# DLRM tower: embedding lookups, pairwise feature products and a three-layer MLP

A Trainium2 kernel in raw Bass, and a series of changes to it. Each change is traced through the code, then its result is given.

The kernel runs 512 samples in four tiles of 128. Seven embedding tables are picked by one-hot matmuls over a high and a low part of each table; the other 19 are gathered row by row into `emb` by Pool and transposed on the tensor engine. Four `ring` banks carry, per tile, eight groups of transposes and eight bunches of pair products, counted by `filled`, and by `emptied` when the vector and scalar engines copy them out. For the first three tiles the sync queue turns the staged products through `pairs_dram` into `z_round`; the last tile goes straight into `z_quad`. Semaphores alone order the engines, and the three layers of each tile but the last are interleaved with a later tile's transposes.

## The inputs

The reference program's inputs, by name, type and shape:

~~~text
r_dense_features: float32 [512, 128]
ids: int32 [512, 26]
tbl_0: float32 [125000, 128]
tbl_1: float32 [12500, 128]
tbl_2: float32 [12500, 128]
tbl_3: float32 [12500, 128]
tbl_4: float32 [1250, 128]
tbl_5: float32 [1250, 128]
tbl_6: float32 [1250, 128]
tbl_7: float32 [1250, 128]
tbl_8: float32 [1000, 128]
tbl_9: float32 [12500, 128]
tbl_10: float32 [1000, 128]
tbl_11: float32 [1000, 128]
tbl_12: float32 [1000, 128]
tbl_13: float32 [1250, 128]
tbl_14: float32 [12500, 128]
tbl_15: float32 [1250, 128]
tbl_16: float32 [1000, 128]
tbl_17: float32 [1250, 128]
tbl_18: float32 [1250, 128]
tbl_19: float32 [12500, 128]
tbl_20: float32 [12500, 128]
tbl_21: float32 [12500, 128]
tbl_22: float32 [1000, 128]
tbl_23: float32 [1000, 128]
tbl_24: float32 [1000, 128]
tbl_25: float32 [1000, 128]
W_top1: float32 [607, 512]
b_top1: float32 [512]
W_top2: float32 [512, 256]
b_top2: float32 [256]
W_top3: float32 [256, 1]
~~~

## The kernel

This version passes the check below.

~~~python
import concourse.bass as bass
from concourse import mybir
from contextlib import ExitStack
BATCH = 512
DIM = 128
TABLES = 26
FEATS = TABLES + 1
ROWS = 128
TILES = BATCH // ROWS
HID1, HID2 = 512, 256
PAIRS = FEATS * (FEATS - 1) // 2
TABLE_BUFS = 3
PICKED = [8, 10, 11, 12, 16, 22, 23]
PICKS = len(PICKED)
PICK_VOCAB = 1000
PICK_CHUNKS = 8
PICK_PARTS = PICK_VOCAB // PICK_CHUNKS
PIECES = 2
GATHERED = [i for i in range(TABLES) if i not in PICKED]
FIXED = 1 + PICKS
SLOTS = [0] + [i + 1 for i in PICKED] + [i + 1 for i in GATHERED]
RING = 4
GROUP_SIZES = [4, 3, 3, 3, 2, 2, 1, 1]
GROUPS = [range(sum(GROUP_SIZES[:g]), sum(GROUP_SIZES[:g + 1])) for g in range(len(GROUP_SIZES))]
BUNCH = 16
BUNCHES = ROWS // BUNCH
USES = len(GROUPS) + BUNCHES
assert sum(GROUP_SIZES) == len(GATHERED) and USES % RING == 0 and len(GROUPS) % RING == 0
WD_AT = 2
EARLY, LATE = range(0, 4), range(4, 8)
GROUPS_AFTER_PICK = [(), (0,), (1,), (2,), (3,4), (5,), (6, 7)]
SPAN = (FEATS - 1) // 2
ROUND_CHUNKS = 3
ROUND_COLS = FEATS // ROUND_CHUNKS
ROUND_ROWS = ROUND_COLS * SPAN
PITCH = FEATS + SPAN
assert FEATS % 2 and ROUND_CHUNKS * ROUND_COLS == FEATS
STAGE_PARTS = [(0, SPAN + 1, 0, SPAN, 0), (SPAN + 1, FEATS, 1, FEATS - 1, SPAN + 1), (0, SPAN, SPAN + 1, FEATS, FEATS)]
QUADS, QUAD = 4, 32
PAIR_ROWS = FEATS - 1
QUAD_CHUNKS = -(-PAIR_ROWS // QUADS)
H1_TILES = HID1 // 128
H2_TILES = HID2 // 128
def dlrm_tower(nc, dense_t, ids, ids_picked, tables, w_dense, w_round, w_quad, b1, w2, b2, w3, pairs_dram, out):
    fp32 = mybir.dt.float32
    fp32r = mybir.dt.float32r
    i32 = mybir.dt.int32
    ALU = mybir.AluOpType
    ACT = mybir.ActivationFunctionType
    ctx = ExitStack()
    with ctx:
        def sb(name, shape, dt=fp32):
            return ctx.enter_context(nc.sbuf_tensor(name, shape, dt))
        def bank(name):
            return ctx.enter_context(nc.psum_tensor(name, [128, 512], fp32))
        def sem(name):
            return ctx.enter_context(nc.semaphore(name))
        idx = sb("idx", [ROWS, TILES, TABLES], i32)
        emb = sb("emb", [ROWS, 2, len(GATHERED), DIM])
        fixedT = sb("fixedT", [DIM, FIXED, BATCH])
        embT = sb("embT", [DIM, ROWS, FEATS])
        pick_ids = sb("pick_ids", [PICK_PARTS, PICKS, BATCH], i32)
        vocab = sb("vocab", [PICK_PARTS, PICK_CHUNKS])
        one_hot = [sb(f"one_hot{b}", [PICK_PARTS, PICK_CHUNKS, BATCH], fp32r) for b in range(2)]
        table = sb("table", [PICK_PARTS, TABLE_BUFS, PICK_CHUNKS * DIM])
        high = [sb(f"high{b}", [PICK_PARTS, PICK_CHUNKS * DIM], fp32r) for b in range(2)]
        low = [sb(f"low{b}", [PICK_PARTS, PICK_CHUNKS * DIM], fp32r) for b in range(2)]
        stage = sb("stage", [FEATS, FEATS, ROWS])
        z_round = sb("z_round", [ROUND_ROWS, TILES - 1, ROUND_CHUNKS, ROWS])
        z_quad = sb("z_quad", [128, QUAD_CHUNKS, ROWS])
        h1 = sb("h1", [128, H1_TILES, ROWS])
        h2 = sb("h2", [128, H2_TILES, ROWS])
        y = sb("y", [1, BATCH])
        wd_in2 = sb("wd_in2", [DIM, 2, HID1])
        wd_sb = sb("wd_sb", [DIM, HID1])
        w_round_sb = sb("w_round_sb", [ROUND_ROWS, ROUND_CHUNKS, HID1])
        w_quad_sb = sb("w_quad_sb", [128, QUAD_CHUNKS, HID1])
        w2_sb = sb("w2_sb", [128, H1_TILES, HID2])
        w3_sb = sb("w3_sb", [128, H2_TILES])
        b1_sb = sb("b1_sb", [128, H1_TILES])
        b2_sb = sb("b2_sb", [128, H2_TILES])
        ident = sb("ident", [128, 128])
        ring = [bank(f"ring{b}") for b in range(RING)]
        ps_h1 = [bank(f"ps_h1{b}") for b in range(2)]
        ps_h2 = [bank(f"ps_h2{m}") for m in range(H2_TILES)]
        ps_y = ps_h2[0][0:1, ROWS:2 * ROWS]
        ps_pick = ps_h2
        idx0_in = sem("idx0_in")
        idx_in = sem("idx_in")
        dense_in = sem("dense_in")
        pick_ids_in = [sem(f"pick_ids_in{i}") for i in range(PICKS)]
        table_in = [sem(f"table_in{i}") for i in range(PICKS)]
        gathered = [[sem(f"gathered{b}_{g}") for g in range(len(GROUPS))] for b in range(2)]
        wd_in = sem("wd_in")
        w_round_in = sem("w_round_in")
        w_quad_in = sem("w_quad_in")
        w2_in = sem("w2_in")
        b1_in = sem("b1_in")
        b2_in = sem("b2_in")
        w3_in = sem("w3_in")
        ident_clear = sem("ident_clear")
        ident_ready = sem("ident_ready")
        vocab_ready = sem("vocab_ready")
        z_clear = sem("z_clear")
        wd_ready = sem("wd_ready")
        high_ready = sem("high_ready")
        low_ready = sem("low_ready")
        one_hot_ready = sem("one_hot_ready")
        picked = sem("picked")
        pick_out = sem("pick_out")
        pairs_out = sem("pairs_out")
        pairs_in = sem("pairs_in")
        fixed_placed = sem("fixed_placed")
        first_placed = sem("first_placed")
        filled = sem("filled")
        emptied = [sem(f"emptied{b}") for b in range(RING)]
        h1_sum = sem("h1_sum")
        h1_ready = [sem(f"h1_ready{b}") for b in range(2)]
        h2_sum = sem("h2_sum")
        h2_ready = [sem(f"h2_ready{k}") for k in range(H2_TILES)]
        y_sum = sem("y_sum")
        y_ready = sem("y_ready")
        out_done = sem("out_done")
        block = ctx.enter_context(nc.Block())
        def group_use(t, g):
            return t * USES + g
        def bunch_use(t, i):
            return t * USES + len(GROUPS) + i
        def copy_group(eng, copy, t, g):
            eng.wait_ge(filled, group_use(t, g) + 1)
            k = len(GROUPS[g])
            src = ring[g % RING][:, 0:k * ROWS].rearrange("p (f s) -> p s f", f=k)
            first = FIXED + GROUPS[g][0]
            copy(embT[:, :, first:first + k], src).then_inc(emptied[g % RING], 1)
        def stage_bunch(eng, copy, t, i):
            eng.wait_ge(filled, bunch_use(t, i) + 1)
            src = ring[i % RING][0:FEATS, 0:BUNCH * FEATS].rearrange("p (s g) -> p g s", g=FEATS)
            copy(stage[:, :, i * BUNCH:(i + 1) * BUNCH], src).then_inc(emptied[i % RING], 1)
        def place_bunch(eng, copy, i):
            eng.wait_ge(filled, bunch_use(TILES - 1, i) + 1)
            src = ring[i % RING][0:PAIR_ROWS, 0:BUNCH * FEATS].rearrange("p (s g) -> p g s", g=FEATS)
            for j in range(QUADS):
                cols = src[:, 1 + j::QUADS, :]
                last = copy(z_quad[QUAD * j:QUAD * j + PAIR_ROWS, 0:cols.shape[1], i * BUNCH:(i + 1) * BUNCH], cols)
            last.then_inc(emptied[i % RING], 1)
        @block.sync
        def _(sp):
            ids_v = ids.rearrange("(t p) f -> p t f", p=ROWS)
            sp.dma_start(idx[:, 0, :], ids_v[:, 0, :]).then_inc(idx0_in, 16)
            sp.dma_start(fixedT[:, 0, :], dense_t).then_inc(dense_in, 16)
            for i in range(1, PICKS):
                if i >= 2:
                    sp.wait_ge(high_ready, i - 1)
                if i >= TABLE_BUFS:
                    sp.wait_ge(low_ready, i - TABLE_BUFS + 1)
                if i == WD_AT:
                    sp.dma_start(idx[:, 1:TILES, :], ids_v[:, 1:TILES, :]).then_inc(idx_in, 16)
                    sp.dma_start(wd_in2[:, :, :], w_dense).then_inc(wd_in, 16)
                sp.dma_start(pick_ids[:, i, :], ids_picked[i:i + 1, :].to_broadcast([PICK_PARTS, BATCH])
                             ).then_inc(pick_ids_in[i], 16)
                sp.dma_start(table[:, i % TABLE_BUFS, :], tables[PICKED[i]].rearrange("(p c) d -> p (c d)", c=PICK_CHUNKS)
                             ).then_inc(table_in[i], 16)
            sp.wait_ge(high_ready, PICKS - 1)
            sp.dma_start(b1_sb[:, :], b1).then_inc(b1_in, 16)
            sp.dma_start(b2_sb[:, :], b2).then_inc(b2_in, 16)
            sp.dma_start(w3_sb[:, :], w3).then_inc(w3_in, 16)
            sp.dma_start(w_round_sb[:, :, :], w_round).then_inc(w_round_in, 16)
            sp.dma_start(w2_sb[:, :, :], w2.rearrange("(k p) n -> p k n", p=128)).then_inc(w2_in, 16)
            def turn_pairs(t):
                for b in range(RING):
                    sp.wait_ge(emptied[b], (t + 1) * (USES // RING))
                for f, f_end, g, g_end, row in STAGE_PARTS:
                    to = pairs_dram[t, 0:FEATS * PITCH, :].rearrange("(g f) s -> f g s", f=PITCH)
                    sp.dma_start(to[row:row + f_end - f, g:g_end, :], stage[f:f_end, g:g_end, :]).then_inc(pairs_out, 16)
                sp.wait_ge(pairs_out, (t + 1) * (16 * len(STAGE_PARTS)))
                turned = pairs_dram[t, :, :].rearrange("(g r) s -> g r s", r=PITCH + 1)
                if t:
                    sp.wait_ge(pairs_in, t * (16 * ROUND_CHUNKS))
                for c in range(ROUND_CHUNKS):
                    sp.dma_start(z_round[:, t, c, :], turned[c * ROUND_COLS:(c + 1) * ROUND_COLS, 1:SPAN + 1, :]
                                 ).then_inc(pairs_in, 16)
            turn_pairs(0)
            sp.dma_start(w_quad_sb[:, :, :], w_quad).then_inc(w_quad_in, 16)
            for t in range(1, TILES - 1):
                turn_pairs(t)
            sp.wait_ge(y_ready, TILES)
            sp.dma_start(out.rearrange("b o -> o b"), y[:, :]).then_inc(out_done, 16)
            sp.wait_ge(out_done, 16)
        @block.gpsimd
        def _(pool):
            nc.gpsimd.memset(ident[:, :], 0.0).then_inc(ident_clear, 1)
            nc.gpsimd.iota(vocab[:, :], [[1, PICK_CHUNKS]], base=0, channel_multiplier=PICK_CHUNKS,
                           allow_small_or_imprecise_dtypes=True).then_inc(vocab_ready, 1)
            pool.wait_ge(ident_clear, 1)
            nc.gpsimd.affine_select(out=ident[:, :], in_=ident[:, :], compare_op=ALU.not_equal, fill=1.0,
                                    base=0, pattern=[[-1, 128]], channel_multiplier=1).then_inc(ident_ready, 1)
            nc.gpsimd.memset(z_quad[:, :, :], 0.0).then_inc(z_clear, 1)
            pool.wait_ge(idx0_in, 16)
            for t in range(TILES):
                if t == 1:
                    pool.wait_ge(idx_in, 16)
                for g, feats in enumerate(GROUPS):
                    if t >= 2:
                        pool.wait_ge(filled, group_use(t - 2, g) + 1)
                    for k in feats:
                        i = GATHERED[k]
                        pool.indirect_dma_start(emb[:, t % 2, k, :], None, tables[i],
                                                bass.IndirectOffsetOnAxis(idx[:, t, i:i + 1], 0)
                                                ).then_inc(gathered[t % 2][g], 16)
        @block.tensor
        def _(pe):
            def transpose_group(t, g):
                pe.wait_ge(gathered[t % 2][g], (t // 2 + 1) * (16 * len(GROUPS[g])))
                if t or g >= RING:
                    pe.wait_ge(emptied[g % RING], t * (USES // RING) + g // RING)
                for n, k in enumerate(GROUPS[g]):
                    last = nc.tensor.transpose(ring[g % RING][:, n * ROWS:(n + 1) * ROWS], emb[:, t % 2, k, :], ident[:, :])
                last.then_inc(filled, 1)
            def pick_table(i):
                pe.wait_ge(high_ready, i + 1)
                if i >= 2:
                    pe.wait_ge(pick_out, i - 1)
                for n, part in enumerate((high[i % 2], low[i % 2])):
                    if n:
                        pe.wait_ge(low_ready, i + 1)
                    for c in range(PICK_CHUNKS):
                        if n == 0:
                            pe.wait_ge(one_hot_ready, i * PICK_CHUNKS + c + 1)
                        last = nc.tensor.matmul(ps_pick[i % 2][:, :], part[:, c * DIM:(c + 1) * DIM],
                                                one_hot[i % 2][:, c, :], start=(c == 0 and n == 0),
                                                stop=(c == PICK_CHUNKS - 1 and n == 1))
                last.then_inc(picked, 1)
            def pair_products(t):
                pe.wait_ge(fixed_placed, t + 1)
                pe.wait_ge(first_placed, 1)
                for b in range(RING):
                    pe.wait_ge(emptied[b], bunch_use(t, b) // RING if isinstance(t, int)
                               else t * (USES // RING) + len(GROUPS) // RING)
                for i in range(BUNCHES):
                    if i >= RING:
                        pe.wait_ge(emptied[i % RING], t * (USES // RING) + (len(GROUPS) + i) // RING)
                    for n in range(BUNCH):
                        s = i * BUNCH + n
                        last = nc.tensor.matmul(ring[i % RING][0:FEATS, n * FEATS:(n + 1) * FEATS],
                                                embT[:, s, :], embT[:, s, :], start=True, stop=True)
                    last.then_inc(filled, 1)
            def h1_out(n):
                return ps_h1[n // 2][:, (n % 2) * ROWS:(n % 2 + 1) * ROWS]
            def layer1(t):
                pe.wait_ge(wd_ready, 1)
                pe.wait_ge(w_round_in, 16)
                for n in range(H1_TILES):
                    nc.tensor.matmul(h1_out(n), wd_sb[:, n * 128:(n + 1) * 128], fixedT[:, 0, bass.ds(t * ROWS, ROWS)],
                                     start=(n % 2 == 0), stop=False, skip_group_check=True)
                    if n == 0:
                        pe.wait_ge(pairs_in, (t + 1) * (16 * ROUND_CHUNKS))
                    for c in range(ROUND_CHUNKS):
                        last = nc.tensor.matmul(h1_out(n), w_round_sb[:, c, n * 128:(n + 1) * 128],
                                                z_round[:, t, c, :], start=False,
                                                stop=(c == ROUND_CHUNKS - 1), skip_group_check=True)
                    if n % 2:
                        last.then_inc(h1_sum, 1)
            def last_layer1_dense():
                for n in range(H1_TILES):
                    nc.tensor.matmul(h1_out(n), wd_sb[:, n * 128:(n + 1) * 128], fixedT[:, 0, (TILES - 1) * ROWS:],
                                     start=(n % 2 == 0), stop=False, skip_group_check=True)
            def last_layer1_pairs():
                pe.wait_ge(w_quad_in, 16)
                for b in range(RING):
                    pe.wait_ge(emptied[b], TILES * (USES // RING))
                for n in range(H1_TILES):
                    for q in range(QUAD_CHUNKS):
                        last = nc.tensor.matmul(h1_out(n), w_quad_sb[:, q, n * 128:(n + 1) * 128], z_quad[:, q, :],
                                                start=False, stop=(q == QUAD_CHUNKS - 1), skip_group_check=True)
                    if n % 2:
                        last.then_inc(h1_sum, 1)
            def layer2(t):
                pe.wait_ge(w2_in, 16)
                for b in range(2):
                    pe.wait_ge(h1_ready[b], t + 1)
                    for m in range(H2_TILES):
                        for k in (2 * b, 2 * b + 1):
                            last = nc.tensor.matmul(ps_h2[m][:, 0:ROWS], w2_sb[:, k, m * 128:(m + 1) * 128],
                                                    h1[:, k, :], start=(k == 0), stop=(k == H1_TILES - 1))
                        if b:
                            last.then_inc(h2_sum, 1)
            def layer3(t):
                pe.wait_ge(w3_in, 16)
                for k in range(H2_TILES):
                    pe.wait_ge(h2_ready[k], t + 1)
                    last = nc.tensor.matmul(ps_y, w3_sb[:, k:k + 1], h2[:, k, :],
                                            start=(k == 0), stop=(k == H2_TILES - 1))
                last.then_inc(y_sum, 1)
            pe.wait_ge(ident_ready, 1)
            for i in range(PICKS):
                pick_table(i)
                for g in GROUPS_AFTER_PICK[i]:
                    transpose_group(0, g)
            pair_products(0)
            for g in EARLY:
                transpose_group(1, g)
            for t in range(1, TILES - 1):
                for g in LATE:
                    transpose_group(t, g)
                pair_products(t)
                for g in EARLY[:1]:
                    transpose_group(t + 1, g)
                layer1(t - 1)
                for g in EARLY[1:2]:
                    transpose_group(t + 1, g)
                layer2(t - 1)
                for g in EARLY[2:]:
                    transpose_group(t + 1, g)
                layer3(t - 1)
            t = TILES - 1
            layer1(t - 1)
            transpose_group(t, LATE[0])
            layer2(t - 1)
            transpose_group(t, LATE[1])
            layer3(t - 1)
            last_layer1_dense()
            transpose_group(t, LATE[2])
            transpose_group(t, LATE[3])
            pair_products(t)
            last_layer1_pairs()
            layer2(t)
            layer3(t)
        @block.vector
        def _(dve):
            dve.wait_ge(vocab_ready, 1)
            for i in range(PICKS):
                if i == WD_AT + 1:
                    dve.wait_ge(wd_in, 16)
                    nc.vector.tensor_tensor(wd_sb[:, :], wd_in2[:, 0, :], wd_in2[:, 1, :],
                                            ALU.add).then_inc(wd_ready, 1)
                dve.wait_ge(pick_ids_in[i], 16)
                if i >= 2:
                    dve.wait_ge(picked, i - 1)
                for c in range(PICK_CHUNKS):
                    nc.vector.tensor_scalar(one_hot[i % 2][:, c, :], pick_ids[:, i, :], vocab[:, c:c + 1], None,
                                            ALU.is_equal).then_inc(one_hot_ready, 1)
                dve.wait_ge(high_ready, i + 1)
                nc.vector.tensor_tensor(low[i % 2][:, :], table[:, i % TABLE_BUFS, :], high[i % 2][:, :].bitcast(fp32),
                                        ALU.subtract).then_inc(low_ready, 1)
            dve.wait_ge(b1_in, 16)
            dve.wait_ge(b2_in, 16)
            def activate_h1(t):
                dve.wait_ge(h1_sum, t * 2 + 1)
                for n in (0, 1):
                    last = nc.vector.tensor_scalar(h1[:, n, :], ps_h1[0][:, n * ROWS:(n + 1) * ROWS],
                                                   b1_sb[:, n:n + 1], 0.0, ALU.add, ALU.max)
                last.then_inc(h1_ready[0], 1)
            def activate_h2(t):
                dve.wait_ge(h2_sum, t * H2_TILES + 1)
                nc.vector.tensor_scalar(h2[:, 0, :], ps_h2[0][:, 0:ROWS], b2_sb[:, 0:1], 0.0,
                                        ALU.add, ALU.max).then_inc(h2_ready[0], 1)
            def keep_y(t):
                dve.wait_ge(y_sum, t + 1)
                to = y[:, bass.ds(t * ROWS, ROWS)]
                nc.vector.tensor_copy(to, ps_y).then_inc(y_ready, 1)
            def stage_bunches(t):
                for i in range(0, BUNCHES, 2):
                    stage_bunch(dve, nc.vector.tensor_copy, t, i)
            def group(t, g):
                copy_group(dve, nc.vector.tensor_copy, t, g)
            stage_bunches(0)
            for g in EARLY[0::2]:
                group(1, g)
            for t in range(1, TILES - 1):
                for g in LATE[0::2]:
                    group(t, g)
                dve.wait_ge(pairs_out, t * (16 * len(STAGE_PARTS)))
                stage_bunches(t)
                group(t + 1, EARLY[0])
                activate_h1(t - 1)
                activate_h2(t - 1)
                group(t + 1, EARLY[2])
                keep_y(t - 1)
            t = TILES - 1
            activate_h1(t - 1)
            group(t, LATE[0])
            activate_h2(t - 1)
            keep_y(t - 1)
            group(t, LATE[2])
            dve.wait_ge(z_clear, 1)
            for i in range(0, BUNCHES, 2):
                place_bunch(dve, nc.vector.tensor_copy, i)
            activate_h1(t)
            activate_h2(t)
            keep_y(t)
        @block.scalar
        def _(act):
            act.dma_start(pick_ids[:, 0, :], ids_picked[0:1, :].to_broadcast([PICK_PARTS, BATCH])
                          ).then_inc(pick_ids_in[0], 16)
            act.dma_start(table[:, 0, :], tables[PICKED[0]].rearrange("(p c) d -> p (c d)", c=PICK_CHUNKS)
                          ).then_inc(table_in[0], 16)
            def copy_pick(i):
                act.wait_ge(picked, i + 1)
                nc.scalar.copy(fixedT[:, 1 + i, :], ps_pick[i % 2][:, :]).then_inc(pick_out, 1)
            for i in range(PICKS):
                act.wait_ge(table_in[i], 16)
                if i >= 2:
                    act.wait_ge(picked, i - 1)
                nc.scalar.copy(high[i % 2][:, :], table[:, i % TABLE_BUFS, :]).then_inc(high_ready, 1)
                if i >= 1:
                    copy_pick(i - 1)
                    for g in GROUPS_AFTER_PICK[i - 1]:
                        copy_group(act, nc.scalar.copy, 0, g)
            act.wait_ge(pick_out, PICKS - 1)
            act.wait_ge(dense_in, 16)
            nc.scalar.copy(embT[:, :, 0:PICKS], fixedT[:, 0:PICKS, 0:ROWS].rearrange("p f s -> p s f")
                           ).then_inc(first_placed, 1)
            act.wait_ge(picked, PICKS)
            nc.scalar.copy(embT[:, :, PICKS], ps_pick[(PICKS - 1) % 2][:, 0:ROWS]).then_inc(fixed_placed, 1)
            for g in GROUPS_AFTER_PICK[PICKS - 1]:
                copy_group(act, nc.scalar.copy, 0, g)
            copy_pick(PICKS - 1)
            act.wait_ge(pick_out, PICKS)
            act.wait_ge(b1_in, 16)
            act.wait_ge(b2_in, 16)
            def activate_h1(t):
                act.wait_ge(h1_sum, t * 2 + 2)
                for n in (2, 3):
                    last = nc.scalar.activation(h1[:, n, :], ps_h1[1][:, (n - 2) * ROWS:(n - 1) * ROWS],
                                                ACT.Relu, bias=b1_sb[:, n:n + 1])
                last.then_inc(h1_ready[1], 1)
            def activate_h2(t):
                act.wait_ge(h2_sum, t * H2_TILES + 2)
                nc.scalar.activation(h2[:, 1, :], ps_h2[1][:, 0:ROWS], ACT.Relu,
                                     bias=b2_sb[:, 1:2]).then_inc(h2_ready[1], 1)
            def stage_bunches(t):
                for i in range(1, BUNCHES, 2):
                    stage_bunch(act, nc.scalar.copy, t, i)
            def group(t, g):
                copy_group(act, nc.scalar.copy, t, g)
            def place_fixed(t):
                act.wait_ge(filled, group_use(t, 0) + 1)
                nc.scalar.copy(embT[:, :, 0:FIXED],
                               fixedT[:, :, bass.ds(t * ROWS, ROWS)].rearrange("p f s -> p s f")
                               ).then_inc(fixed_placed, 1)
            stage_bunches(0)
            place_fixed(1)
            for g in EARLY[1::2]:
                group(1, g)
            for t in range(1, TILES - 1):
                for g in LATE[1::2]:
                    group(t, g)
                act.wait_ge(pairs_out, t * (16 * len(STAGE_PARTS)))
                stage_bunches(t)
                place_fixed(t + 1)
                activate_h1(t - 1)
                group(t + 1, EARLY[1])
                activate_h2(t - 1)
                group(t + 1, EARLY[3])
            t = TILES - 1
            activate_h1(t - 1)
            group(t, LATE[1])
            activate_h2(t - 1)
            group(t, LATE[3])
            act.wait_ge(z_clear, 1)
            for i in range(1, BUNCHES, 2):
                place_bunch(act, nc.scalar.copy, i)
            activate_h1(t)
            activate_h2(t)
def lay_out(inputs):
    import numpy as np
    arrays = {"dense_t": np.asarray(inputs["r_dense_features"]).T, "ids": inputs["ids"]}
    arrays["ids_picked"] = np.asarray(inputs["ids"])[:, PICKED].T
    for i in range(TABLES):
        arrays[f"tbl_{i}"] = inputs[f"tbl_{i}"]
    w1 = np.asarray(inputs["W_top1"])
    arrays["w_dense"] = np.stack([w1[:DIM], w1[DIM + PAIRS:]], axis=1)
    w_round = np.zeros((ROUND_ROWS, ROUND_CHUNKS, HID1), w1.dtype)
    w_quad = np.zeros((128, QUAD_CHUNKS, HID1), w1.dtype)
    row = DIM
    for a in range(FEATS):
        for b in range(a + 1, FEATS):
            f, g = sorted((SLOTS.index(a), SLOTS.index(b)))
            q, j = divmod(g - 1, QUADS)
            w_quad[QUAD * j + f, q] = w1[row]
            d = g - f
            if d > SPAN:
                f, d = g, FEATS - d
            w_round[f % ROUND_COLS * SPAN + d - 1, f // ROUND_COLS] = w1[row]
            row += 1
    arrays["w_round"] = w_round
    arrays["w_quad"] = w_quad
    arrays["b1"] = np.asarray(inputs["b_top1"]).reshape(H1_TILES, 128).T
    arrays["w2"] = inputs["W_top2"]
    arrays["b2"] = np.asarray(inputs["b_top2"]).reshape(H2_TILES, 128).T
    arrays["w3"] = np.asarray(inputs["W_top3"]).reshape(H2_TILES, 128).T
    return {name: np.ascontiguousarray(a) for name, a in arrays.items()}
def kernel(**inputs):
    import concourse.bacc as _bacc
    from concourse import mybir as _mybir
    from concourse.bass_utils import run_bass_kernel_spmd as _run
    nc = _bacc.Bacc("TRN2", target_bir_lowering=False, num_devices=1)
    arrays = lay_out(inputs)
    ap = {name: nc.dram_tensor(f"in_{name}", a.shape, _mybir.dt.from_np(a.dtype), kind="ExternalInput").ap()
          for name, a in arrays.items()}
    out = nc.dram_tensor("out_y", (BATCH, 1), _mybir.dt.float32, kind="ExternalOutput").ap()
    pairs_dram = nc.dram_tensor("pairs_dram", (TILES - 1, FEATS * (PITCH + 1), ROWS), _mybir.dt.float32,
                                kind="Internal").ap()
    dlrm_tower(nc, ap["dense_t"], ap["ids"], ap["ids_picked"], [ap[f"tbl_{i}"] for i in range(TABLES)],
               ap["w_dense"], ap["w_round"], ap["w_quad"], ap["b1"], ap["w2"], ap["b2"], ap["w3"], pairs_dram, out)
    r = _run(nc, [{f"in_{name}": a for name, a in arrays.items()}], core_ids=[0])
    return r.results[0]["out_y"]
~~~

## The check

Each version is built for the chip and then run in the instruction-level simulator with its race detector on. The run must end, and the outputs must be finite and agree with the reference within bounds. A version can fail by a data race (a PSUM bank conflict among them), a semaphore race, a deadlock, NaN or inf, wrong values, a read of memory that it has not written, or a refusal by the build. The simulator fills memory that was never written with NaN and refuses most reads of bytes that still belong to an earlier tile.

## Change 1, to the kernel above

~~~diff
--- before.py
+++ after.py
@@ -15,6 +15,7 @@
 PICK_VOCAB = 1000
 PICK_CHUNKS = 8
 PICK_PARTS = PICK_VOCAB // PICK_CHUNKS
+DVE_CHUNKS = PICK_CHUNKS - 1
 PIECES = 2
 GATHERED = [i for i in range(TABLES) if i not in PICKED]
 FIXED = 1 + PICKS
@@ -61,6 +62,8 @@
         embT = sb("embT", [DIM, ROWS, FEATS])
         pick_ids = sb("pick_ids", [PICK_PARTS, PICKS, BATCH], i32)
         vocab = sb("vocab", [PICK_PARTS, PICK_CHUNKS])
+        vocab_last = sb("vocab_last", [PICK_PARTS, 1])
+        distance = sb("distance", [PICK_PARTS, BATCH])
         one_hot = [sb(f"one_hot{b}", [PICK_PARTS, PICK_CHUNKS, BATCH], fp32r) for b in range(2)]
         table = sb("table", [PICK_PARTS, TABLE_BUFS, PICK_CHUNKS * DIM])
         high = [sb(f"high{b}", [PICK_PARTS, PICK_CHUNKS * DIM], fp32r) for b in range(2)]
@@ -102,6 +105,8 @@
         ident_ready = sem("ident_ready")
         vocab_ready = sem("vocab_ready")
         z_clear = sem("z_clear")
+        distance_ready = sem("distance_ready")
+        act_hot_ready = sem("act_hot_ready")
         wd_ready = sem("wd_ready")
         high_ready = sem("high_ready")
         low_ready = sem("low_ready")
@@ -191,6 +196,8 @@
             nc.gpsimd.memset(ident[:, :], 0.0).then_inc(ident_clear, 1)
             nc.gpsimd.iota(vocab[:, :], [[1, PICK_CHUNKS]], base=0, channel_multiplier=PICK_CHUNKS,
                            allow_small_or_imprecise_dtypes=True).then_inc(vocab_ready, 1)
+            nc.gpsimd.iota(vocab_last[:, :], [[0, 1]], base=1 - PICK_CHUNKS, channel_multiplier=-PICK_CHUNKS,
+                           allow_small_or_imprecise_dtypes=True).then_inc(vocab_ready, 1)
             pool.wait_ge(ident_clear, 1)
             nc.gpsimd.affine_select(out=ident[:, :], in_=ident[:, :], compare_op=ALU.not_equal, fill=1.0,
                                     base=0, pattern=[[-1, 128]], channel_multiplier=1).then_inc(ident_ready, 1)
@@ -225,7 +232,10 @@
                         pe.wait_ge(low_ready, i + 1)
                     for c in range(PICK_CHUNKS):
                         if n == 0:
-                            pe.wait_ge(one_hot_ready, i * PICK_CHUNKS + c + 1)
+                            if c < DVE_CHUNKS:
+                                pe.wait_ge(one_hot_ready, i * DVE_CHUNKS + c + 1)
+                            else:
+                                pe.wait_ge(act_hot_ready, i + 1)
                         last = nc.tensor.matmul(ps_pick[i % 2][:, :], part[:, c * DIM:(c + 1) * DIM],
                                                 one_hot[i % 2][:, c, :], start=(c == 0 and n == 0),
                                                 stop=(c == PICK_CHUNKS - 1 and n == 1))
@@ -314,14 +324,12 @@
                 layer3(t - 1)
             t = TILES - 1
             layer1(t - 1)
-            transpose_group(t, LATE[0])
+            for g in LATE:
+                transpose_group(t, g)
             layer2(t - 1)
-            transpose_group(t, LATE[1])
+            pair_products(t)
             layer3(t - 1)
             last_layer1_dense()
-            transpose_group(t, LATE[2])
-            transpose_group(t, LATE[3])
-            pair_products(t)
             last_layer1_pairs()
             layer2(t)
             layer3(t)
@@ -329,19 +337,17 @@
         def _(dve):
             dve.wait_ge(vocab_ready, 1)
             for i in range(PICKS):
-                if i == WD_AT + 1:
-                    dve.wait_ge(wd_in, 16)
-                    nc.vector.tensor_tensor(wd_sb[:, :], wd_in2[:, 0, :], wd_in2[:, 1, :],
-                                            ALU.add).then_inc(wd_ready, 1)
                 dve.wait_ge(pick_ids_in[i], 16)
                 if i >= 2:
                     dve.wait_ge(picked, i - 1)
-                for c in range(PICK_CHUNKS):
+                for c in range(DVE_CHUNKS):
                     nc.vector.tensor_scalar(one_hot[i % 2][:, c, :], pick_ids[:, i, :], vocab[:, c:c + 1], None,
                                             ALU.is_equal).then_inc(one_hot_ready, 1)
                 dve.wait_ge(high_ready, i + 1)
                 nc.vector.tensor_tensor(low[i % 2][:, :], table[:, i % TABLE_BUFS, :], high[i % 2][:, :].bitcast(fp32),
                                         ALU.subtract).then_inc(low_ready, 1)
+            dve.wait_ge(wd_in, 16)
+            nc.vector.tensor_tensor(wd_sb[:, :], wd_in2[:, 0, :], wd_in2[:, 1, :], ALU.add).then_inc(wd_ready, 1)
             dve.wait_ge(b1_in, 16)
             dve.wait_ge(b2_in, 16)
             def activate_h1(t):
@@ -379,12 +385,12 @@
             t = TILES - 1
             activate_h1(t - 1)
             group(t, LATE[0])
+            group(t, LATE[2])
             activate_h2(t - 1)
-            keep_y(t - 1)
-            group(t, LATE[2])
             dve.wait_ge(z_clear, 1)
             for i in range(0, BUNCHES, 2):
                 place_bunch(dve, nc.vector.tensor_copy, i)
+            keep_y(t - 1)
             activate_h1(t)
             activate_h2(t)
             keep_y(t)
@@ -402,6 +408,13 @@
                 if i >= 2:
                     act.wait_ge(picked, i - 1)
                 nc.scalar.copy(high[i % 2][:, :], table[:, i % TABLE_BUFS, :]).then_inc(high_ready, 1)
+                act.wait_ge(pick_ids_in[i], 16)
+                act.wait_ge(vocab_ready, 2)
+                nc.scalar.activation(distance[:, :], pick_ids[:, i, :], ACT.Square,
+                                     bias=vocab_last[:, :]).then_inc(distance_ready, 1)
+                act.wait_ge(distance_ready, i + 1)
+                nc.scalar.activation(one_hot[i % 2][:, DVE_CHUNKS, :], distance[:, :], ACT.Relu, bias=1.0,
+                                     scale=-1.0).then_inc(act_hot_ready, 1)
                 if i >= 1:
                     copy_pick(i - 1)
                     for g in GROUPS_AFTER_PICK[i - 1]:
@@ -455,8 +468,8 @@
             t = TILES - 1
             activate_h1(t - 1)
             group(t, LATE[1])
+            group(t, LATE[3])
             activate_h2(t - 1)
-            group(t, LATE[3])
             act.wait_ge(z_clear, 1)
             for i in range(1, BUNCHES, 2):
                 place_bunch(act, nc.scalar.copy, i)
~~~

Chunk `DVE_CHUNKS` of each one-hot moves to the scalar engine through `distance`, `wd_sb` is summed after the picks, and the last tile's steps are reordered. Two things are to be checked: whether each Square write to `distance` is ordered after the previous Relu's read, and whether `layer2(t)` writes `ps_h2` only after `keep_y(t - 1)` has read `ps_y`.

For pick `i` the scalar engine writes `distance` in the `ACT.Square` activation and reads it in the `ACT.Relu` activation, which waits `act.wait_ge(distance_ready, i + 1)`. The Relu increments `act_hot_ready`, and only `pick_table` on the tensor engine waits on that. Between the Relu of pick 0 and the Square of pick 1 the scalar engine waits for `table_in[1]`, `pick_ids_in[1]` and `vocab_ready`; the `picked` wait stands under `if i >= 2`, and `copy_pick(0)` follows the second Square. None of these waits passes through the first Relu, so the second Square writes `distance` unordered with that read. On a chip the scalar queue is a strict FIFO and a copy of 1,024 columns stands between the two, so the race detector's rule is what breaks, not the values.

`layer2(t)` waits `pe.wait_ge(h1_ready[0], t + 1)` before its first matmul. That increment comes from `activate_h1(t)`, which follows `keep_y(t - 1)` on the vector engine's FIFO. The `ps_h2` place holds; the check stops at `distance`.

Verdict: it fails with a data race.

Result: the version failed with a data race.

~~~text
RaceCondition: Single-core race (core 0)
WRITE(distance) without proper synchronization with prior op READ(distance) which is Activation instruction #5, but this WRITE is only synchronized with Activation instructions through #4.
Prior Instruction I-1605 : ACT Activation wait:S[distance_ready]>=1 out=[dt.float32r@one_hot0_set+3584:[[4096, 125], [1, 512]]] in=[dt.float32@distance_set:[[512, 125], [1, 512]], 1, -1, 0] func=ActivationFunctionType.Relu  update:S[act_hot_ready]++1
Current Instruction I-1610 : ACT Activation wait:S[vocab_ready]>=2 out=[dt.float32@distance_set:[[512, 125], [1, 512]]] in=[dt.int32@pick_ids_set+512:[[3584, 125], [1, 512]], dt.float32@vocab_last_set:[[1, 125], [1, 1]], 1, 0] func=ActivationFunctionType.Square  update:S[distance_ready]++1
~~~

## Change 2, to the kernel above

~~~diff
--- before.py
+++ after.py
@@ -56,7 +56,7 @@
         def sem(name):
             return ctx.enter_context(nc.semaphore(name))
         idx = sb("idx", [ROWS, TILES, TABLES], i32)
-        emb = sb("emb", [ROWS, 2, len(GATHERED), DIM])
+        emb = sb("emb", [ROWS, len(GATHERED), DIM])
         fixedT = sb("fixedT", [DIM, FIXED, BATCH])
         embT = sb("embT", [DIM, ROWS, FEATS])
         pick_ids = sb("pick_ids", [PICK_PARTS, PICKS, BATCH], i32)
@@ -90,7 +90,7 @@
         dense_in = sem("dense_in")
         pick_ids_in = [sem(f"pick_ids_in{i}") for i in range(PICKS)]
         table_in = [sem(f"table_in{i}") for i in range(PICKS)]
-        gathered = [[sem(f"gathered{b}_{g}") for g in range(len(GROUPS))] for b in range(2)]
+        gathered = [sem(f"gathered{g}") for g in range(len(GROUPS))]
         wd_in = sem("wd_in")
         w_round_in = sem("w_round_in")
         w_quad_in = sem("w_quad_in")
@@ -154,12 +154,12 @@
                 if i >= TABLE_BUFS:
                     sp.wait_ge(low_ready, i - TABLE_BUFS + 1)
                 if i == WD_AT:
-                    sp.dma_start(idx[:, 1:TILES, :], ids_v[:, 1:TILES, :]).then_inc(idx_in, 16)
                     sp.dma_start(wd_in2[:, :, :], w_dense).then_inc(wd_in, 16)
                 sp.dma_start(pick_ids[:, i, :], ids_picked[i:i + 1, :].to_broadcast([PICK_PARTS, BATCH])
                              ).then_inc(pick_ids_in[i], 16)
                 sp.dma_start(table[:, i % TABLE_BUFS, :], tables[PICKED[i]].rearrange("(p c) d -> p (c d)", c=PICK_CHUNKS)
                              ).then_inc(table_in[i], 16)
+            sp.dma_start(idx[:, 1:TILES, :], ids_v[:, 1:TILES, :]).then_inc(idx_in, 16)
             sp.wait_ge(high_ready, PICKS - 1)
             sp.dma_start(b1_sb[:, :], b1).then_inc(b1_in, 16)
             sp.dma_start(b2_sb[:, :], b2).then_inc(b2_in, 16)
@@ -174,8 +174,6 @@
                     sp.dma_start(to[row:row + f_end - f, g:g_end, :], stage[f:f_end, g:g_end, :]).then_inc(pairs_out, 16)
                 sp.wait_ge(pairs_out, (t + 1) * (16 * len(STAGE_PARTS)))
                 turned = pairs_dram[t, :, :].rearrange("(g r) s -> g r s", r=PITCH + 1)
-                if t:
-                    sp.wait_ge(pairs_in, t * (16 * ROUND_CHUNKS))
                 for c in range(ROUND_CHUNKS):
                     sp.dma_start(z_round[:, t, c, :], turned[c * ROUND_COLS:(c + 1) * ROUND_COLS, 1:SPAN + 1, :]
                                  ).then_inc(pairs_in, 16)
@@ -200,21 +198,25 @@
                 if t == 1:
                     pool.wait_ge(idx_in, 16)
                 for g, feats in enumerate(GROUPS):
-                    if t >= 2:
-                        pool.wait_ge(filled, group_use(t - 2, g) + 1)
+                    if t:
+                        pool.wait_ge(filled, group_use(t - 1, g) + 1)
                     for k in feats:
                         i = GATHERED[k]
-                        pool.indirect_dma_start(emb[:, t % 2, k, :], None, tables[i],
+                        pool.indirect_dma_start(emb[:, k, :], None, tables[i],
                                                 bass.IndirectOffsetOnAxis(idx[:, t, i:i + 1], 0)
-                                                ).then_inc(gathered[t % 2][g], 16)
+                                                ).then_inc(gathered[g], 16)
         @block.tensor
         def _(pe):
             def transpose_group(t, g):
-                pe.wait_ge(gathered[t % 2][g], (t // 2 + 1) * (16 * len(GROUPS[g])))
-                if t or g >= RING:
+                if not (isinstance(t, int) and t == 0):
+                    pe.wait_ge(gathered[g], (t + 1) * (16 * len(GROUPS[g])))
                     pe.wait_ge(emptied[g % RING], t * (USES // RING) + g // RING)
+                else:
+                    pe.wait_ge(gathered[g], 16 * len(GROUPS[g]))
+                    if g >= RING:
+                        pe.wait_ge(emptied[g % RING], g // RING)
                 for n, k in enumerate(GROUPS[g]):
-                    last = nc.tensor.transpose(ring[g % RING][:, n * ROWS:(n + 1) * ROWS], emb[:, t % 2, k, :], ident[:, :])
+                    last = nc.tensor.transpose(ring[g % RING][:, n * ROWS:(n + 1) * ROWS], emb[:, k, :], ident[:, :])
                 last.then_inc(filled, 1)
             def pick_table(i):
                 pe.wait_ge(high_ready, i + 1)
@@ -299,7 +301,7 @@
             pair_products(0)
             for g in EARLY:
                 transpose_group(1, g)
-            for t in range(1, TILES - 1):
+            with pe.Fori(1, TILES - 1) as t:
                 for g in LATE:
                     transpose_group(t, g)
                 pair_products(t)
@@ -366,7 +368,7 @@
             stage_bunches(0)
             for g in EARLY[0::2]:
                 group(1, g)
-            for t in range(1, TILES - 1):
+            with dve.Fori(1, TILES - 1) as t:
                 for g in LATE[0::2]:
                     group(t, g)
                 dve.wait_ge(pairs_out, t * (16 * len(STAGE_PARTS)))
@@ -442,7 +444,7 @@
             place_fixed(1)
             for g in EARLY[1::2]:
                 group(1, g)
-            for t in range(1, TILES - 1):
+            with act.Fori(1, TILES - 1) as t:
                 for g in LATE[1::2]:
                     group(t, g)
                 act.wait_ge(pairs_out, t * (16 * len(STAGE_PARTS)))
~~~

The change keeps one `emb` buffer, moves the later `idx` load, drops the `pairs_in` wait in `turn_pairs`, and turns three tile loops into `Fori`. Two things are to be checked: whether each `gathered[g]` count proves that tile's rows are in `emb`, and whether each `pairs_in` count in `layer1` proves that tile's `z_round` has landed.

From tile 1 on, each gather of tile `t` waits `pool.wait_ge(filled, group_use(t - 1, g) + 1)`. That increment follows the transposes of group `g` in tile `t - 1`, which started once `gathered[g]` stood at `t * 16 * len(GROUPS[g])`. All earlier increments have therefore arrived before tile `t`'s gathers start, and only these can complete the next count. The first place holds.

`turn_pairs(t)` issues three loads of `z_round[:, t, c, :]`, 48 on `pairs_in`, and `layer1(0)` waits for 48. Before tile 1's loads the sync queue waits for `emptied[b]` at 8 and `pairs_out` at 96. The tensor engine runs `pair_products(1)` ahead of `layer1(0)`, so neither count needs tile 0's loads to have landed. Tile 0's `c` = 1 and 2 with tile 1's `c` = 0 also make 48 while `z_round[:, 0, 0, :]` is still missing. The Trainium skill ("DMA: Bandwidth & Descriptors") states that DMAs in flight on one semaphore can pass such a wait early; `layer1(0)` then reads unlanded products.

Verdict: it fails with a semaphore race.

Result: the version failed with a semaphore race.

~~~text
SemaphoreRace: SP (I-103) increments semaphore 143:pairs_in from 48 to 64 and is not ordered after PE (I-1674)'s wait for it >= 48, which can be met by SP (I-91) (incremented it to 16), SP (I-92) (incremented it to 32), SP (I-93) (incremented it to 48) and also by SP (I-92) (incremented it to 32), SP (I-93) (incremented it to 48) and this update: on hardware the wait may pass after either.
~~~

## Change 3, to the kernel above

~~~diff
--- before.py
+++ after.py
@@ -56,7 +56,7 @@
         def sem(name):
             return ctx.enter_context(nc.semaphore(name))
         idx = sb("idx", [ROWS, TILES, TABLES], i32)
-        emb = sb("emb", [ROWS, 2, len(GATHERED), DIM])
+        emb = sb("emb", [ROWS, len(GATHERED), DIM])
         fixedT = sb("fixedT", [DIM, FIXED, BATCH])
         embT = sb("embT", [DIM, ROWS, FEATS])
         pick_ids = sb("pick_ids", [PICK_PARTS, PICKS, BATCH], i32)
@@ -90,7 +90,7 @@
         dense_in = sem("dense_in")
         pick_ids_in = [sem(f"pick_ids_in{i}") for i in range(PICKS)]
         table_in = [sem(f"table_in{i}") for i in range(PICKS)]
-        gathered = [[sem(f"gathered{b}_{g}") for g in range(len(GROUPS))] for b in range(2)]
+        gathered = [sem(f"gathered{g}") for g in range(len(GROUPS))]
         wd_in = sem("wd_in")
         w_round_in = sem("w_round_in")
         w_quad_in = sem("w_quad_in")
@@ -200,21 +200,25 @@
                 if t == 1:
                     pool.wait_ge(idx_in, 16)
                 for g, feats in enumerate(GROUPS):
-                    if t >= 2:
-                        pool.wait_ge(filled, group_use(t - 2, g) + 1)
+                    if t:
+                        pool.wait_ge(filled, group_use(t - 1, g) + 1)
                     for k in feats:
                         i = GATHERED[k]
-                        pool.indirect_dma_start(emb[:, t % 2, k, :], None, tables[i],
+                        pool.indirect_dma_start(emb[:, k, :], None, tables[i],
                                                 bass.IndirectOffsetOnAxis(idx[:, t, i:i + 1], 0)
-                                                ).then_inc(gathered[t % 2][g], 16)
+                                                ).then_inc(gathered[g], 16)
         @block.tensor
         def _(pe):
             def transpose_group(t, g):
-                pe.wait_ge(gathered[t % 2][g], (t // 2 + 1) * (16 * len(GROUPS[g])))
-                if t or g >= RING:
+                if not (isinstance(t, int) and t == 0):
+                    pe.wait_ge(gathered[g], (t + 1) * (16 * len(GROUPS[g])))
                     pe.wait_ge(emptied[g % RING], t * (USES // RING) + g // RING)
+                else:
+                    pe.wait_ge(gathered[g], 16 * len(GROUPS[g]))
+                    if g >= RING:
+                        pe.wait_ge(emptied[g % RING], g // RING)
                 for n, k in enumerate(GROUPS[g]):
-                    last = nc.tensor.transpose(ring[g % RING][:, n * ROWS:(n + 1) * ROWS], emb[:, t % 2, k, :], ident[:, :])
+                    last = nc.tensor.transpose(ring[g % RING][:, n * ROWS:(n + 1) * ROWS], emb[:, k, :], ident[:, :])
                 last.then_inc(filled, 1)
             def pick_table(i):
                 pe.wait_ge(high_ready, i + 1)
@@ -299,7 +303,7 @@
             pair_products(0)
             for g in EARLY:
                 transpose_group(1, g)
-            for t in range(1, TILES - 1):
+            with pe.Fori(1, TILES - 1) as t:
                 for g in LATE:
                     transpose_group(t, g)
                 pair_products(t)
@@ -442,7 +446,7 @@
             place_fixed(1)
             for g in EARLY[1::2]:
                 group(1, g)
-            for t in range(1, TILES - 1):
+            with act.Fori(1, TILES - 1) as t:
                 for g in LATE[1::2]:
                     group(t, g)
                 act.wait_ge(pairs_out, t * (16 * len(STAGE_PARTS)))
~~~

The change keeps one `emb` buffer with one `gathered` semaphore per group and turns the middle-tile loops of the tensor and scalar engines into `Fori`. Two things are to be checked: whether `filled` at `group_use(t - 1, g) + 1` orders each gather after the reads of the same `emb` rows, and whether the `emptied` counts in `pair_products` are right for a register `t`.

The tensor engine adds one to `filled` per ring use: a tile's eight groups in order, then its eight bunches, so group `g` of tile `t` is number `16 * t + g + 1`. The increment sits on the group's last transpose, and the Trainium skill ("TensorE: Matmul & The Clock Gate") has matmuls complete in program order. A gather that waits for `group_use(t - 1, g) + 1` is thus behind every transpose that read its `emb[:, k, :]`. Those transposes had waited for `t * 16 * len(GROUPS[g])` on `gathered[g]`, so two tiles' increments never mix.

For an integer, `bunch_use(t, b) // RING` is `(16 * t + 8 + b) // 4`, which is `4 * t + 2` for banks 0 to 3. The register branch `t * (USES // RING) + len(GROUPS) // RING` is also `4 * t + 2`: 6 and 10 on the two trips. Groups `b` and `b + 4` have then been copied out. Bunches 4 to 7 wait for `4 * t + 3`, the copy of bunch `i - 4`. Both copying engines add one per copy, so each count is reached.

Verdict: it passes the check.

Result: the version passed the check.

## Change 4, on top of change 3

~~~diff
--- before.py
+++ after.py
@@ -154,12 +154,12 @@
                 if i >= TABLE_BUFS:
                     sp.wait_ge(low_ready, i - TABLE_BUFS + 1)
                 if i == WD_AT:
-                    sp.dma_start(idx[:, 1:TILES, :], ids_v[:, 1:TILES, :]).then_inc(idx_in, 16)
                     sp.dma_start(wd_in2[:, :, :], w_dense).then_inc(wd_in, 16)
                 sp.dma_start(pick_ids[:, i, :], ids_picked[i:i + 1, :].to_broadcast([PICK_PARTS, BATCH])
                              ).then_inc(pick_ids_in[i], 16)
                 sp.dma_start(table[:, i % TABLE_BUFS, :], tables[PICKED[i]].rearrange("(p c) d -> p (c d)", c=PICK_CHUNKS)
                              ).then_inc(table_in[i], 16)
+            sp.dma_start(idx[:, 1:TILES, :], ids_v[:, 1:TILES, :]).then_inc(idx_in, 16)
             sp.wait_ge(high_ready, PICKS - 1)
             sp.dma_start(b1_sb[:, :], b1).then_inc(b1_in, 16)
             sp.dma_start(b2_sb[:, :], b2).then_inc(b2_in, 16)
@@ -370,7 +370,7 @@
             stage_bunches(0)
             for g in EARLY[0::2]:
                 group(1, g)
-            for t in range(1, TILES - 1):
+            with dve.Fori(1, TILES - 1) as t:
                 for g in LATE[0::2]:
                     group(t, g)
                 dve.wait_ge(pairs_out, t * (16 * len(STAGE_PARTS)))
~~~

The change moves the load of `idx[:, 1:TILES, :]` from `WD_AT` to after the pick loop and turns the vector engine's middle-tile loop into `Fori`. Two things are to be checked: whether the sync queue reaches the moved load without depending on gathers that wait on `idx_in`, and whether the vector engine's `filled` counts and `y` slices are right for a register `t`.

In the pick loop the sync queue's last waits are `high_ready` at 5 and `low_ready` at 4, for `i == 6`. The fifth `high` copy on the scalar engine follows `copy_pick(2)` and the copies of groups 0 and 1 of tile 0. Their transposes need gathers of tile 0, which wait on `idx0_in`, the first load on the sync queue, and on Pool's own `ident_clear`. The fourth `low` needs `wd_in`, whose load is still issued at `WD_AT`. Pool's `idx_in` wait stands behind all of tile 0's gathers, so nothing ahead of the moved load depends on it.

The vector engine's `Fori` makes trips `t` = 1 and 2. `copy_group` waits for `16 * t + g + 1` and `stage_bunch` for `16 * t + 8 + i + 1`, the order in which the tensor engine raises `filled`. `keep_y(t - 1)` waits for `y_sum` at `t` and writes 128 columns from `(t - 1) * ROWS`: 0, then 128. The two calls after the loop write from 256 and 384, so all 512 columns of `y` are written once and `y_ready` reaches 4.

Verdict: it passes the check.

Result: the version passed the check.

## Change 5, to the kernel above

~~~diff
--- before.py
+++ after.py
@@ -15,6 +15,7 @@
 PICK_VOCAB = 1000
 PICK_CHUNKS = 8
 PICK_PARTS = PICK_VOCAB // PICK_CHUNKS
+DVE_CHUNKS = PICK_CHUNKS - 1
 PIECES = 2
 GATHERED = [i for i in range(TABLES) if i not in PICKED]
 FIXED = 1 + PICKS
@@ -61,6 +62,8 @@
         embT = sb("embT", [DIM, ROWS, FEATS])
         pick_ids = sb("pick_ids", [PICK_PARTS, PICKS, BATCH], i32)
         vocab = sb("vocab", [PICK_PARTS, PICK_CHUNKS])
+        vocab_last = sb("vocab_last", [PICK_PARTS, 1])
+        distance = sb("distance", [PICK_PARTS, BATCH])
         one_hot = [sb(f"one_hot{b}", [PICK_PARTS, PICK_CHUNKS, BATCH], fp32r) for b in range(2)]
         table = sb("table", [PICK_PARTS, TABLE_BUFS, PICK_CHUNKS * DIM])
         high = [sb(f"high{b}", [PICK_PARTS, PICK_CHUNKS * DIM], fp32r) for b in range(2)]
@@ -102,6 +105,8 @@
         ident_ready = sem("ident_ready")
         vocab_ready = sem("vocab_ready")
         z_clear = sem("z_clear")
+        distance_ready = sem("distance_ready")
+        act_hot_ready = sem("act_hot_ready")
         wd_ready = sem("wd_ready")
         high_ready = sem("high_ready")
         low_ready = sem("low_ready")
@@ -191,6 +196,8 @@
             nc.gpsimd.memset(ident[:, :], 0.0).then_inc(ident_clear, 1)
             nc.gpsimd.iota(vocab[:, :], [[1, PICK_CHUNKS]], base=0, channel_multiplier=PICK_CHUNKS,
                            allow_small_or_imprecise_dtypes=True).then_inc(vocab_ready, 1)
+            nc.gpsimd.iota(vocab_last[:, :], [[0, 1]], base=1 - PICK_CHUNKS, channel_multiplier=-PICK_CHUNKS,
+                           allow_small_or_imprecise_dtypes=True).then_inc(vocab_ready, 1)
             pool.wait_ge(ident_clear, 1)
             nc.gpsimd.affine_select(out=ident[:, :], in_=ident[:, :], compare_op=ALU.not_equal, fill=1.0,
                                     base=0, pattern=[[-1, 128]], channel_multiplier=1).then_inc(ident_ready, 1)
@@ -225,7 +232,10 @@
                         pe.wait_ge(low_ready, i + 1)
                     for c in range(PICK_CHUNKS):
                         if n == 0:
-                            pe.wait_ge(one_hot_ready, i * PICK_CHUNKS + c + 1)
+                            if c < DVE_CHUNKS:
+                                pe.wait_ge(one_hot_ready, i * DVE_CHUNKS + c + 1)
+                            else:
+                                pe.wait_ge(act_hot_ready, i + 1)
                         last = nc.tensor.matmul(ps_pick[i % 2][:, :], part[:, c * DIM:(c + 1) * DIM],
                                                 one_hot[i % 2][:, c, :], start=(c == 0 and n == 0),
                                                 stop=(c == PICK_CHUNKS - 1 and n == 1))
@@ -314,14 +324,12 @@
                 layer3(t - 1)
             t = TILES - 1
             layer1(t - 1)
-            transpose_group(t, LATE[0])
+            for g in LATE:
+                transpose_group(t, g)
             layer2(t - 1)
-            transpose_group(t, LATE[1])
+            pair_products(t)
             layer3(t - 1)
             last_layer1_dense()
-            transpose_group(t, LATE[2])
-            transpose_group(t, LATE[3])
-            pair_products(t)
             last_layer1_pairs()
             layer2(t)
             layer3(t)
@@ -329,19 +337,17 @@
         def _(dve):
             dve.wait_ge(vocab_ready, 1)
             for i in range(PICKS):
-                if i == WD_AT + 1:
-                    dve.wait_ge(wd_in, 16)
-                    nc.vector.tensor_tensor(wd_sb[:, :], wd_in2[:, 0, :], wd_in2[:, 1, :],
-                                            ALU.add).then_inc(wd_ready, 1)
                 dve.wait_ge(pick_ids_in[i], 16)
                 if i >= 2:
                     dve.wait_ge(picked, i - 1)
-                for c in range(PICK_CHUNKS):
+                for c in range(DVE_CHUNKS):
                     nc.vector.tensor_scalar(one_hot[i % 2][:, c, :], pick_ids[:, i, :], vocab[:, c:c + 1], None,
                                             ALU.is_equal).then_inc(one_hot_ready, 1)
                 dve.wait_ge(high_ready, i + 1)
                 nc.vector.tensor_tensor(low[i % 2][:, :], table[:, i % TABLE_BUFS, :], high[i % 2][:, :].bitcast(fp32),
                                         ALU.subtract).then_inc(low_ready, 1)
+            dve.wait_ge(wd_in, 16)
+            nc.vector.tensor_tensor(wd_sb[:, :], wd_in2[:, 0, :], wd_in2[:, 1, :], ALU.add).then_inc(wd_ready, 1)
             dve.wait_ge(b1_in, 16)
             dve.wait_ge(b2_in, 16)
             def activate_h1(t):
@@ -379,12 +385,12 @@
             t = TILES - 1
             activate_h1(t - 1)
             group(t, LATE[0])
+            group(t, LATE[2])
             activate_h2(t - 1)
-            keep_y(t - 1)
-            group(t, LATE[2])
             dve.wait_ge(z_clear, 1)
             for i in range(0, BUNCHES, 2):
                 place_bunch(dve, nc.vector.tensor_copy, i)
+            keep_y(t - 1)
             activate_h1(t)
             activate_h2(t)
             keep_y(t)
@@ -402,6 +408,15 @@
                 if i >= 2:
                     act.wait_ge(picked, i - 1)
                 nc.scalar.copy(high[i % 2][:, :], table[:, i % TABLE_BUFS, :]).then_inc(high_ready, 1)
+                act.wait_ge(pick_ids_in[i], 16)
+                act.wait_ge(vocab_ready, 2)
+                if i:
+                    act.wait_ge(act_hot_ready, i)
+                nc.scalar.activation(distance[:, :], pick_ids[:, i, :], ACT.Square,
+                                     bias=vocab_last[:, :]).then_inc(distance_ready, 1)
+                act.wait_ge(distance_ready, i + 1)
+                nc.scalar.activation(one_hot[i % 2][:, DVE_CHUNKS, :], distance[:, :], ACT.Relu, bias=1.0,
+                                     scale=-1.0).then_inc(act_hot_ready, 1)
                 if i >= 1:
                     copy_pick(i - 1)
                     for g in GROUPS_AFTER_PICK[i - 1]:
@@ -455,8 +470,8 @@
             t = TILES - 1
             activate_h1(t - 1)
             group(t, LATE[1])
+            group(t, LATE[3])
             activate_h2(t - 1)
-            group(t, LATE[3])
             act.wait_ge(z_clear, 1)
             for i in range(1, BUNCHES, 2):
                 place_bunch(act, nc.scalar.copy, i)
~~~

The change computes the last one-hot chunk on the scalar engine through `distance`, with a wait on `act_hot_ready` before its reuse, and reorders the `wd_sb` sum and the last tile's steps. Two things are to be checked: whether every write and read of `distance` is ordered, and whether the last tile's order on the engines leaves no circular wait through `emptied` and `y_sum`.

The Square of pick `i` writes `distance` and, from pick 1 on, waits `act.wait_ge(act_hot_ready, i)`. That count is reached when the Relu of pick `i - 1` has completed, its read included. The Relu waits `act.wait_ge(distance_ready, i + 1)`, the completion of its own Square. These two activations are the only accesses to `distance`, so each write and each read is ordered.

In the last tile the transposes of groups 4 to 7 need `emptied` at 13, given by the early copies in the loop's last trip. `activate_h1(2)` and the copies of groups 4 to 7 need only `layer1(2)` and those transposes. `layer2(2)` therefore gets `h1_ready` at 3 and `pair_products(3)` gets `emptied` at 14. `place_bunch` needs `filled` and the early `z_clear`, so the banks reach 15 and then 16 without `y_sum`. `layer3(2)` needs `h2_ready` at 3, raised before the placing starts. `keep_y(2)` then finds `y_sum` at 3, and `activate_h1(3)` after it releases `layer2(3)`. No wait closes a circle.

Verdict: it passes the check.

Result: the version passed the check.

## Change 6, on top of change 5

~~~diff
--- before.py
+++ after.py
@@ -340,7 +340,7 @@
                 dve.wait_ge(pick_ids_in[i], 16)
                 if i >= 2:
                     dve.wait_ge(picked, i - 1)
-                for c in range(DVE_CHUNKS):
+                for c in range(PICK_CHUNKS):
                     nc.vector.tensor_scalar(one_hot[i % 2][:, c, :], pick_ids[:, i, :], vocab[:, c:c + 1], None,
                                             ALU.is_equal).then_inc(one_hot_ready, 1)
                 dve.wait_ge(high_ready, i + 1)
~~~

The change lets the vector engine compute all `PICK_CHUNKS` chunks of each one-hot, while the scalar engine's part and the waits in `pick_table` stay as they are. Two things are to be checked: whether each `one_hot_ready` count in `pick_table` proves that the chunk it guards is written, and whether all writes to `one_hot[i % 2][:, DVE_CHUNKS, :]` are ordered.

The vector engine now adds 8 to `one_hot_ready` per pick, while `pick_table` waits for `i * DVE_CHUNKS + c + 1`. For pick 0 that is `c + 1` and right. For pick 1 it is `c + 8`, but chunk `c` of pick 1 is written at `8 + c + 1`, so the wait passes one chunk early, and pick `i` is short by `i`. From pick 1 on the counts do not prove their chunks.

`one_hot[0][:, DVE_CHUNKS, :]` has two writers at pick 0: the vector engine's `tensor_scalar` with `c` = 7 and the scalar engine's Relu. Before that Relu the scalar engine waits on `table_in[0]`, `pick_ids_in[0]`, `vocab_ready` and its own `distance_ready`; none is raised by the vector engine. The two writes are unordered, a data race. Both write the same zeros and ones, so on a chip this pair leaves the values right; the short counts are the real harm. The pair is met first, since pick 0's last high matmul waits for that Relu through `act_hot_ready` before pick 1's matmuls begin.

Verdict: it fails with a data race.

Result: the version failed with a data race.

~~~text
RaceCondition: Single-core race (core 0)
WRITE(one_hot0) without proper synchronization with prior op WRITE(one_hot0) which is DVE instruction #8, but this WRITE is only synchronized with DVE instructions through #0.
Prior Instruction I-1425 : DVE TensorScalarPtr out=[dt.float32r@one_hot0_set+3584:[[4096, 125], [1, 512]]] in=[dt.int32@pick_ids_set:[[3584, 125], [1, 512]], dt.float32@vocab_set+7:[[8, 125], [1, 1]]] op0=AluOpType.is_equal reverse0=False op1=AluOpType.bypass reverse1=False apply_transpose=False is_tensor_scalar_addr=False is_scalar_tensor_tensor=False is_tensor_tensor_scan=False negate_second_output=False  update:S[one_hot_ready]++1
[cut]
~~~

## Change 7, on top of change 4

~~~diff
--- before.py
+++ after.py
@@ -154,6 +154,7 @@
                 if i >= TABLE_BUFS:
                     sp.wait_ge(low_ready, i - TABLE_BUFS + 1)
                 if i == WD_AT:
+                    sp.dma_start(idx[:, 1:TILES, :], ids_v[:, 1:TILES, :]).then_inc(idx_in, 16)
                     sp.dma_start(wd_in2[:, :, :], w_dense).then_inc(wd_in, 16)
                 sp.dma_start(pick_ids[:, i, :], ids_picked[i:i + 1, :].to_broadcast([PICK_PARTS, BATCH])
                              ).then_inc(pick_ids_in[i], 16)
~~~

The change adds a load of `idx[:, 1:TILES, :]` at `WD_AT`, incrementing `idx_in`, and keeps the same load after the pick loop. Two things are to be checked: whether every gather from tile 1 on is ordered against all writes to `idx`, and whether the wait for 16 on `idx_in` identifies one whole load when both increment it.

Pool waits `pool.wait_ge(idx_in, 16)` at `t == 1`, then for group 0 only `filled` at 1, and its tile 1 gathers read `idx[:, 1, i:i + 1]` and raise `gathered[0]` above 64. Two loads write those bytes. The one at `WD_AT` can meet the count alone and let the gathers start. The other follows pick 6, behind `high_ready` at 5 and `low_ready` at 4. Through those waits the sync queue knows of groups of tile 0, since the tensor engine transposes tile 1 only after all picks. Nothing orders the later load after tile 1's reads, so it writes `idx` in a race with them.

Each load adds 16, one from each of 16 engines, and the sync queue never waits on `idx_in` between the two. But the fourth `low` follows the wait on `wd_in`, whose load comes behind the first `idx` load on the same 16 engines, so the count names the load at `WD_AT`. The later load's write into `idx` is the fault. It brings the same ids, harmless to values on a chip.

Verdict: it fails with a data race.

Result: the version failed with a data race.

~~~text
RaceCondition: Single-core race (core 0)
WRITE(idx) without proper synchronization with prior op READ(idx) that updates gathered0 to 80, but this WRITE only waited on gathered0 >= 64. The current op is SDMA packets on HWDGE queue of SP (qSPDynamicHW) engines 0,1,2,3,4,5,6,7,8,9,10,11,12,13,14,15 (#16 on engine 0).
Prior Instruction I-194 :  PL DMACopy out=[dt.float32@emb_set:[[2432, 128], [1, 128]]] in=[dt.float32@in_tbl_0_set:[[128, 125000], [1, 128]], dt.int32@idx_set+26:[[104, 128], [1, 1]], R[Pool_last_index_192]] queue=qPoolDynamic mode=Copy oob_is_err=True cce_op=AluOpType.bypass single_packet=False ant_dge_precooked=False  update:S[gathered0]+=16
[cut]
~~~
